# A change to a kernel

A Trainium2 kernel in raw Bass. Each change is traced through the code before it is run; then its result is given, and at the end why.

## The inputs

From the reference program:

~~~python
kernel_name = 'mk_cond_resid_d2_seqx_r4_3362b5'
~~~

The reference program's inputs, by name, type and shape:

~~~text
x: float32 [32, 64, 1024]
itok_B_8_3872: int32 [32]
itok_B_3_7: int32 [32]
L0_cond_log_dt: float32 [64]
L0_cond_C: float32 [64, 64, 2]
L0_cond_log_A_real: float32 [64, 64]
L0_cond_A_imag: float32 [64, 64]
L0_cond_D: float32 [64]
L1_cond_weight: float32 [8, 1024, 1024]
~~~

## The kernel

This version passes the check below. Parts that the changes do not touch are left out, as marked.

~~~python
import math
from contextlib import ExitStack
import concourse.bass as bass
from concourse import mybir
class Chain:
    def __init__(self, engine, semaphore):
# ... lines 7 to 24 stand in the diff
    GH = 8
    NG = H // GH
    NPAIR = GH // 2
    S = 32
    KROW = L + P
    Q = 4
    CQ = NB // Q
    SLOTS = (B + NA) // 2
    SURE = B // 2
    POS = 2 * (SLOTS + 1)
    FIELDS = 8
# ... lines 36 to 41 stand in the diff
    PI_BELOW = 3.141592
    LOG2E = 1.0 / math.log(2.0)
    LN2_HI = 0.693359375
    LN2_LO = math.log(2.0) - LN2_HI
    ctx = ExitStack()
    with ctx:
        def sem(name):
            return ctx.enter_context(nc.semaphore(name))
        def tile(where, name, shape, dt=f32):
            return where.enter_context(nc.sbuf_tensor(name, shape, dt))
        z = tile(ctx, "z", [P, H, COL])
        z_group = z[:, :, :].rearrange("p (g h) n -> p g (h n)", g=NG)
        z_pair = z[:, :, :].rearrange("p (k e) n -> p k e n", e=2)
        z_hcb = z[:, :, :].rearrange("p h (c b) -> p c h b", c=NB)
# ... lines 56 to 63 left out
        with ExitStack() as early:
            mag = tile(early, "mag", [P, 2, H, S])
            phase = tile(early, "phase", [P, 2, GH, S])
            turns = tile(early, "turns", [P, 2, GH, S], i32)
            sine = tile(early, "sine", [P, 2, GH, S])
            factor = tile(early, "factor", [P, 2, GH, S])
            swapped = tile(early, "swapped", [P, GH, S])
# ... lines 71 to 83 stand in the diff
        taken = [0]
# ... lines 85 to 93 stand in the diff
        scale2 = small_tile(2 * H, i32)
# ... lines 95 to 131 stand in the diff
        below = ctl_tile(B)
        same = ctl_tile(B)
        rank = ctl_tile(1)
        iota_a = ctl_tile(NA)
        is_a = ctl_tile(NA * B)
        count = ctl_tile(NA)
        pairs_i = ctl_tile(NA, i32)
        less = ctl_tile(NA)
        before = ctl_tile(1)
# ... lines 141 to 143 left out
        values = ctl_tile(3)
        row = ctl_tile(7 * POS)[0:1, :].rearrange("p (f n) -> p f n", f=7)
        banks = [ctx.enter_context(nc.psum_tensor(f"bank{i}", [P, 512], f32)) for i in range(6)]
        conv_ps = banks[0:NPAIR]
        k_ps = banks[4]
        table_ps = banks[5]
        slot_ps = [[banks[0], banks[1]], [banks[2], banks[3]]]
# ... lines 151 to 158 stand in the diff
        dre_ready = sem("dre_ready")
        e_ready = sem("e_ready")
        mag_ready = sem("mag_ready")
# ... lines 162 to 168 stand in the diff
        factor_ready, swap_ready = sem("factor_ready"), sem("swap_ready")
        left_ready = sem("left_ready")
        skip_ready = sem("skip_ready")
        k_made, k_out = sem("k_made"), sem("k_out")
        k_stored = sem("k_stored")
        zeros_ready, zeros_stored = sem("zeros_ready"), sem("zeros_stored")
# ... lines 175 to 181 stand in the diff
        w_used = sem("w_used")
        z_hi_ready, z_lo_ready = sem("z_hi_ready"), sem("z_lo_ready")
        out_act, out_dve = sem("out_act"), sem("out_dve")
        stored = [sem("stored0"), sem("stored1")]
        all_stored = sem("all_stored")
        NCONST = 16
        block = ctx.enter_context(nc.Block())
        def field(engine, s, f, top):
            return engine.value_load(table[0:1, bass.ds(s * FIELDS + f, 1)], min_val=0, max_val=top)
# ... lines 191 to 201 left out
        def last_slot(engine, body):
            but_two = engine.value_load(table[0:1, SLOTS * FIELDS + F_NUMBER:SLOTS * FIELDS + F_NUMBER + 1],
                                  min_val=SURE - 2, max_val=SLOTS - 2)
            odd = field(engine, SLOTS, F_ODD, 1)
            with engine.If(odd == 1):
                body(but_two, 0)
            with engine.Else():
# ... lines 209 to 228 stand in the diff
                    sp.wait_ge(x_in_sem, 16 * g)
                if not (isinstance(g, int) and g < 2):
                    sp.wait_ge(conv_done, (g - 1) * NPAIR)
                sp.dma_start(x_rev[:, bass.ds(g % 2, 1), :].rearrange("p o n -> p (o n)"),
                             x_rev_in[bass.ds(g, 1)].rearrange("o p n -> (o p) n")).then_inc(x_rev_in_sem, 16)
                sp.dma_start(z_group[:, bass.ds(g, 1), :].rearrange("p o n -> p (o n)"),
# ... lines 235 to 271 stand in the diff
                        sp.sem_inc(raw_in[q], 16)
            def store_slot(s, par):
                b0 = field(sp, s, F_B0, B - 1)
                b1 = field(sp, s, F_B1, B - 1)
                two = field(sp, s, F_TWO, 1)
                sp.wait_ge(out_act, s + 1)
                sp.wait_ge(out_dve, s + 1)
                sp.dma_start(out[bass.ds(b0, 1)].rearrange("o h n -> (o h) n"),
                             o_tile[0:H, par, :]).then_inc(stored[par], 16)
                sp.dma_start(out[bass.ds(b1, 1)].rearrange("o h n -> (o h) n"),
                             o_tile[H:P, par, :], cond=two == 1).then_inc(stored[par], 16)
# ... lines 283 to 295 left out
        def _(pool):
            chain = Chain(pool, pool_step)
# ... lines 298 to 316 left out
            chain.link(nc.gpsimd.affine_select(out=corner, in_=corner, compare_op=ALU.is_equal, fill=0.0,
                                               base=0, pattern=[[1, S]], channel_multiplier=S))
            chain.link(nc.gpsimd.memset(below, 1.0))
            chain.link(nc.gpsimd.affine_select(out=below, in_=below, compare_op=ALU.is_gt, fill=0.0,
                                               base=0, pattern=[[-1, B]], channel_multiplier=1))
            chain.link(nc.gpsimd.memset(ident[:, :], 1.0))
            chain.link(nc.gpsimd.affine_select(out=ident[:, :], in_=ident[:, :], compare_op=ALU.is_equal, fill=0.0,
# ... lines 324 to 335 stand in the diff
                chain.turn(base + PER * g)
                pool.wait_ge(factor_ready, g + 1)
                if not (isinstance(g, int) and g == 0):
                    pool.wait_ge(k_made, g)
                chain.link(nc.gpsimd.tensor_tensor(left[:, :, :], factor[:, 0, :, :],
                                                   alpha[:, bass.ds(g * GH, GH)].unsqueeze(2).to_broadcast([P, GH, S]),
                                                   ALU.mult))
                pool.wait_ge(swap_ready, 2 * (g + 1))
                chain.link(nc.gpsimd.tensor_tensor(swapped[:, :, :], swapped[:, :, :],
                                                   beta[:, bass.ds(g * GH, GH)].unsqueeze(2).to_broadcast([P, GH, S]),
                                                   ALU.mult))
                nc.gpsimd.tensor_tensor(left[:, :, :], left[:, :, :], swapped[:, :, :], ALU.add).then_inc(left_ready, 1)
                if not (isinstance(g, int) and g == 0):
# ... lines 349 to 357 stand in the diff
                                            z_pair[:, bass.ds(n, 1)].rearrange("p o e n -> p (o e n)"),
                                            mid[:, k % 2, :, :].rearrange("p e n -> p (e n)"), ALU.add).then_inc(added, 1)
            left_factor(0)
            left_factor(1)
            with pool.Fori(0, NG - 2) as g:
                left_factor(g + 2)
                add_masked(g)
            add_masked(NG - 2)
            def add_identity(s):
                for q in range(Q):
                    pool.wait_ge(raw_in[q], 16 * (s + 1))
                    for c in range(CQ * q, CQ * (q + 1)):
# ... lines 370 to 376 stand in the diff
                    add_identity(s)
                with pool.Else():
                    pool.wait_ge(diag_ready, NB * s)
                    pool.sem_inc(diag_ready, NB)
            pool.wait_ge(table_ready, 1)
            with pool.Fori(1, SLOTS) as s:
# ... lines 383 to 394 stand in the diff
                    act.wait_ge(factor_ready, g)
                nc.scalar.activation(sine[:, :, :, :].rearrange("p e h s -> p (e h s)"),
                                     phase[:, :, :, :].rearrange("p e h s -> p (e h s)"),
                                     ACT.Sin, bias=halfpi).then_inc(sine_ready, 1)
                act.wait_ge(factor_ready, g + 1)
                if not (isinstance(g, int) and g == 0):
                    act.wait_ge(left_ready, g)
                nc.scalar.copy(swapped[0:N, :, :], factor[N:P, 0, :, :]).then_inc(swap_ready, 1)
                nc.scalar.copy(swapped[N:P, :, :], factor[0:N, 0, :, :]).then_inc(swap_ready, 1)
# ... lines 404 to 413 stand in the diff
                for q in range(Q):
                    act.wait_ge(diag_ready, NB * s + CQ * (q + 1))
                    if not (isinstance(s, int) and s == 0):
                        act.wait_ge(w_used, Q * (s - 1) + q + 1)
# ... lines 418 to 431 stand in the diff
                    act.wait_ge(stored[par], 32 * t)
                nc.scalar.copy(o_tile[:, par, 0:HALF], slot_ps[par][0][:, :]).then_inc(out_act, 1)
            def slot(s, par, t):
                gather_high(s, par)
                first = field(act, s, F_FIRST, 1)
                with act.If(first == 1):
                    split_high(s)
                with act.Else():
                    act.wait_ge(w_hi_ready, Q * s)
                    act.sem_inc(w_hi_ready, Q)
                finish(s - 1, 1 - par, t - 1 + par)
            def finish_last(m, par):
                act.wait_ge(w_used, Q * (m + 2))
                act.wait_ge(stored[par], 16 * (m + (1 - par)))
# ... lines 446 to 453 stand in the diff
        def _(dve):
            v = nc.vector
            chain = Chain(dve, dve_step)
            link = chain.link
            steps = Chain(dve, angle_step)
            def expm1_parts(x, n):
                k, r, e = kint[:, 0:n], rest[:, 0:n], expm[:, 0:n]
                link(v.tensor_scalar(x, x, -87.0, 88.0, ALU.max, ALU.min))
                link(v.tensor_scalar(k, x, LOG2E, None, ALU.mult))
                link(v.scalar_tensor_tensor(r, k, -LN2_HI, x, ALU.mult, ALU.add))
                link(v.scalar_tensor_tensor(r, k, -LN2_LO, r, ALU.mult, ALU.add))
                link(v.tensor_scalar(e, r, 1.0 / math.factorial(7), None, ALU.mult))
                for d in range(6, 0, -1):
                    link(v.scalar_tensor_tensor(e, e, 1.0 / math.factorial(d), r, ALU.add, ALU.mult))
                link(v.tensor_scalar(scale2[:, 0:n], k, 127.0, float(1 << 23), ALU.add, ALU.mult))
            def reduce_angle(r, k, x, quarters, limits, last, link=link):
                if quarters is None:
                    link(v.tensor_scalar(k, x, INV_2PI, None, ALU.mult))
                else:
                    link(v.tensor_scalar(k, x, INV_2PI, quarters, ALU.mult, ALU.add))
                link(v.scalar_tensor_tensor(x, k, -TWO_PI_HI, x, ALU.mult, ALU.add))
# ... lines 475 to 488 stand in the diff
                if not (isinstance(g, int) and g == 0):
                    dve.wait_ge(sine_ready, g)
                steps.link(v.tensor_tensor(phase[:, :, :, :],
                                     phase_dim[:, bass.ds(g * GH, GH)].unsqueeze(1).unsqueeze(3).to_broadcast([P, 2, GH, S]),
                                     power.rearrange("p (e s) -> p e s", e=2).unsqueeze(2).to_broadcast([P, 2, GH, S]),
                                     ALU.mult))
                flat = [a[:, :, :, :].rearrange("p e h s -> p (e h s)") for a in (phase, turns, phase)]
# ... lines 496 to 502 stand in the diff
                                ALU.mult).then_inc(factor_ready, 1)
            def k_rows_out(g):
                dve.wait_ge(k_made, g + 1)
                dve.wait_ge(skip_ready, g + 1)
                if not (isinstance(g, int) and g == 0):
                    dve.wait_ge(k_stored, 16 * g)
                v.tensor_tensor(k_tile[:, :, :].rearrange("a h b -> a (h b)"), k_ps[0:S, 0:GH * S],
                                k_skip[:, :, :].rearrange("a h b -> a (h b)"), ALU.add).then_inc(k_out, 1)
            def mask_pair(g, k):
                n = g * NPAIR + k
                dve.wait_ge(conv_done, n + 1)
                if not (isinstance(n, int) and n < 2):
                    dve.wait_ge(added, n - 1)
                v.tensor_tensor(mid[:, k % 2, :, :], conv_ps[k][:, :].rearrange("p (e n) -> p e n", e=2),
# ... lines 517 to 547 stand in the diff
            link(v.tensor_scalar(same, ids[:, 0:B], own, None, ALU.is_equal))
            link(v.tensor_tensor(same, same, below, ALU.mult))
            link(v.reduce_sum(rank, same, AX))
            is_a3 = is_a.rearrange("p (a b) -> p a b", a=NA)
            link(v.tensor_tensor(is_a3, ids[:, 0:B].unsqueeze(1).to_broadcast([B, NA, B]),
                                 iota_a.unsqueeze(2).to_broadcast([B, NA, B]), ALU.is_equal))
            link(v.reduce_sum(count, is_a3, AX))
            link(v.tensor_scalar(pairs_i, count, 0.5, 0.25, ALU.mult, ALU.add))
            link(v.tensor_scalar(less, iota_a, own, None, ALU.is_lt))
            link(v.tensor_tensor(less, less, pairs_i, ALU.mult))
            link(v.reduce_sum(before, less, AX))
# ... lines 559 to 568 stand in the diff
            link(v_mask)
            dve.wait_ge(table_rows, 1)
            link(v.tensor_copy(row[0:1, 0:3, :], table_ps[0:1, 0:3 * POS].rearrange("p (f n) -> p f n", f=3)))
            there, batch, adapter = (row[0:1, f, :].rearrange("p (s j) -> p j s", j=2) for f in range(3))
# ... lines 573 to 583 left out
            link(v.tensor_tensor(out_t[:, F_B1, :], batch[:, 1, :], fill, ALU.add))
            link(v.tensor_tensor(out_t[:, F_FIRST, :], change, there[:, 0, :], ALU.mult))
            link(v.tensor_copy(out_t[:, F_ADAPTER, :], adapter[:, 0, :]))
            link(v.tensor_copy(out_t[:, F_TWO, :], there[:, 1, :]))
            link(v.tensor_copy(out_t[:, F_ACTIVE, :], there[:, 0, :]))
            link(v.tensor_scalar(out_t[:, F_NUMBER, ns - 1:ns], number, -2.0, None, ALU.add))
            link(v.tensor_scalar(out_t[:, F_ODD, ns - 1:ns], number, 0.5, -0.25, ALU.mult, ALU.add))
# ... lines 591 to 597 stand in the diff
                mask_pair(g, 0)
                factors(g + 2)
                mask_pair(g, 1)
                mask_pair(g, 2)
                k_rows_out(g + 2)
                mask_pair(g, 3)
            turn(0)
            with dve.Fori(1, NG - 2) as g:
                turn(g)
            for k in range(NPAIR):
                mask_pair(NG - 2, k)
            def split_low(s, q):
                dve.wait_ge(w_hi_ready, Q * s + q + 1)
# ... lines 611 to 626 stand in the diff
                    dve.wait_ge(stored[par], 32 * t)
                v.tensor_copy(o_tile[:, par, HALF:L], slot_ps[par][1][:, :]).then_inc(out_dve, 1)
            def slot(s, par, t):
                gather_low(s, par)
                first = field(dve, s, F_FIRST, 1)
                with dve.If(first == 1):
                    for q in range(Q):
                        split_low(s, q)
                with dve.Else():
                    dve.wait_ge(w_lo_ready, Q * s)
                    dve.sem_inc(w_lo_ready, Q)
                finish(s - 1, 1 - par, t - 1 + par)
            def finish_last(m, par):
# ... lines 640 to 646 stand in the diff
        def _(pe):
            mm = nc.tensor.matmul
            def k_rows_made(g):
                pe.wait_ge(left_ready, g + 1)
                if not (isinstance(g, int) and g == 0):
                    pe.wait_ge(k_out, g)
                for i in range(GH):
                    last = mm(k_ps[0:S, i * S:(i + 1) * S], left[:, i, :], factor[:, 1, i, :], start=True, stop=True)
                last.then_inc(k_made, 1)
            def convolve(g, k):
                pe.wait_ge(strip_in[k], 16 * (g + 1))
                if k == 0:
                    pe.wait_ge(x_rev_in_sem, 16 * (g + 1))
                if not (isinstance(g, int) and g == 0):
                    pe.wait_ge(masked, (g - 1) * NPAIR + k + 1)
                for e in range(2):
                    for d in range(NB):
                        col = (2 * k + e) * COL
                        last = mm(conv_ps[k][:, e * COL + d * B:(e + 1) * COL],
                                  strips[:, k, e, d * P:(d + 1) * P],
# ... lines 667 to 679 stand in the diff
                k_rows_made(g + 2)
                convolve(g, 3)
            turn(0)
            with pe.Fori(1, NG - 2) as g:
                turn(g)
            for g in (NG - 2, NG - 1):
                for k in range(NPAIR):
                    convolve(g, k)
            def slot(s, par, t):
                pe.wait_ge(z_lo_ready, 2 * (s + 1))
# ... lines 690 to 692 left out
                for q in range(Q):
                    pe.wait_ge(w_lo_ready, Q * s + q + 1)
                    for c in range(CQ * q, CQ * (q + 1)):
                        for left_, right in ((z_hi, w_hi), (z_hi, w_lo), (z_lo, w_hi)):
                            for half in range(2):
                                last = mm(slot_ps[par][half][:, :], left_[:, par, c, :],
                                          right[:, c, half * HALF:(half + 1) * HALF],
                                          start=(c == 0 and left_ is z_hi and right is w_hi),
# ... lines 701 to 706 stand in the diff
    import numpy as np
    import concourse.bacc as bacc
    from concourse import mybir as mb
    from concourse.bass_utils import run_bass_kernel_spmd
    x = np.asarray(inputs["x"])
# ... lines 712 to 730 stand in the diff
    nc = bacc.Bacc("TRN2", target_bir_lowering=False, num_devices=1)
    args = [nc.dram_tensor(f"in_{k}", v.shape, mb.dt.from_np(v.dtype), kind="ExternalInput").ap() for k, v in arrays.items()]
    out = nc.dram_tensor("out", (B, H, L), mb.dt.float32, kind="ExternalOutput").ap()
    ssm_conv_then_adapter_kernel(nc, *args, out)
    return run_bass_kernel_spmd(nc, [{f"in_{k}": v for k, v in arrays.items()}], core_ids=[0]).results[0]["out"]
~~~

## The check

Each version is built for the chip and then run in the instruction-level simulator with its race detector on. The run must end, and the outputs must be finite and agree with the reference within bounds. A version can fail by a data race, a semaphore race, a deadlock, NaN or inf, wrong values, a read of memory that it has not written, or a refusal by the build. The simulator fills memory that was never written with NaN and refuses most reads of bytes that still belong to an earlier tile. The race detector takes semaphore waits and drains, with what follows from them, as order. Queue order serves between TensorE's matmuls and transposes, except in the row-tile case below; on another engine it does not order a compute instruction's write after an earlier compute instruction's read, whatever the distance. It also counts as data races, when nothing orders them, two engines on one PSUM bank and 32-partition quadrant, reads included; two matmuls from different row tiles of one tiling mode into one bank and quadrant; and two Pool instructions in which different Q7 cores both read or both write the same 16 partitions, the cores being counted from each operand's start partition. A wait on an engine's compute instruction covers its earlier compute instructions. Most reads of SBUF or PSUM bytes last written under another tensor's name are refused, padding included.

## Change 1, to the kernel above

~~~diff
--- before.py
+++ after.py
@@ -7,18 +7,20 @@
         self.engine, self.semaphore, self.base, self.n = engine, semaphore, 0, 0
     def turn(self, base):
         self.base, self.n = base, 0
-    def link(self, instruction):
+    def mark(self, instruction):
         self.n += 1
         instruction.then_inc(self.semaphore, 1)
+    def link(self, instruction):
+        self.mark(instruction)
         self.engine.wait_ge(self.semaphore, self.base + self.n)
-def ssm_conv_then_adapter_kernel(nc, x_in, x_rev_in, ids_in, lens_in, log_dt_in, log_a_in, a_imag_in, c_in, d_in, w_in, out):
+def ssm_conv_then_adapter_kernel(nc, x_in, x_rev_in, control_in, params_in, w_in, out):
     f32, f32r, i32 = mybir.dt.float32, mybir.dt.float32r, mybir.dt.int32
     ALU = mybir.AluOpType
     ACT = mybir.ActivationFunctionType
     AX = mybir.AxisListType.X
     P = 128
     B, H, L = out.shape
-    N = a_imag_in.shape[0]
+    N = P // 2
     NA = w_in.shape[0]
     NB = L // P
     COL = NB * B
@@ -36,6 +38,7 @@
     F_B0, F_B1, F_FIRST, F_ADAPTER, F_TWO, F_ACTIVE, F_NUMBER, F_ODD = range(FIELDS)
     PEEL = 4
     HALF = L // 2
+    MAG_PARTS = ((0, 2 * GH), (2 * GH, H - 2 * GH))
     INV_2PI = 1.0 / (2.0 * math.pi)
     TWO_PI_HI = 6.28125
     TWO_PI_LO = 2.0 * math.pi - TWO_PI_HI
@@ -71,13 +74,12 @@
             left = tile(early, "left", [P, GH, S])
             k_tile = tile(early, "k_tile", [S, GH, S])
             k_skip = tile(early, "k_skip", [S, GH, S])
-            ctl = tile(early, "ctl", [B, 1024])
+            ctl = tile(early, "ctl", [P, 1024])
         w_raw = tile(ctx, "w_raw", [P, NB, L])
-        w_diag = w_raw[:, :, :].rearrange("p c n -> p (c n)")
         with ExitStack() as early:
             strips = tile(early, "strips", [P, NPAIR, 2, L])
             mid = tile(early, "mid", [P, 2, 2, COL])
-            small = tile(early, "small", [P, 36 * H])
+            small = tile(early, "small", [P, 38 * H])
         z_hi = tile(ctx, "z_hi", [P, 2, NB, P], f32r)
         z_lo = tile(ctx, "z_lo", [P, 2, NB, P], f32r)
         o_tile = tile(ctx, "o_tile", [P, 2, L])
@@ -85,9 +87,13 @@
         def small_tile(n, dt=f32, parts=P):
             v = small[0:parts, taken[0]:taken[0] + n]
             taken[0] += n
-            assert taken[0] <= 36 * H
+            assert taken[0] <= 38 * H
             return v if dt == f32 else v.bitcast(dt)
-        exponent = small_tile(2 * H)
+        params = small_tile(6 * H)
+        exponent = params[:, 0:2 * H]
+        a_im, c_ri = params[:, 2 * H:3 * H], params[:, 3 * H:5 * H]
+        c_re, c_im = c_ri[:, 0:H], c_ri[:, H:2 * H]
+        d_row = params[0:S, 5 * H:6 * H]
         kint = small_tile(2 * H, i32)
         rest = small_tile(2 * H)
         expm = small_tile(2 * H)
@@ -95,37 +101,36 @@
         scale2f = scale2.bitcast(f32)
         expd = small_tile(2 * H)
         dt_, ea = expd[:, 0:H], expd[:, H:2 * H]
-        a_im = small_tile(H)
-        c_ri = small_tile(2 * H)
-        c_re, c_im = c_ri[:, 0:H], c_ri[:, H:2 * H]
         dre = small_tile(H)
+        dre_clamped = small_tile(H)
         ang2 = small_tile(2 * H)
         dim = ang2[:, 0:H]
         phase_dim = small_tile(H)
+        angle2 = small_tile(2 * H)
         sin2 = small_tile(2 * H)
-        e_re = small_tile(H)
-        e_im = small_tile(H)
-        n_re = small_tile(H)
-        n_im = small_tile(H)
-        tmp_a = small_tile(H)
-        tmp_b = small_tile(H)
+        e_ri = small_tile(2 * H)
+        c_over_a = ang2
+        signed = c_ri
+        turned = small_tile(2 * H)
+        product = small_tile(2 * H)
+        crossed = small_tile(2 * H)
+        inverse = small_tile(H)
         alpha = small_tile(H)
         beta = small_tile(H)
-        d_row = small_tile(H, parts=S)
         power = small_tile(2 * S)
         cols = small_tile(5)
         quarter, halfpi, sign, lowest, highest = (cols[:, i:i + 1] for i in range(5))
         corner = small_tile(S, parts=S)
         t_iota = small_tile(NB)
-        lens_i = small_tile(B, i32)
-        lens = small_tile(B)
         at = [0]
-        def ctl_tile(n, dt=f32):
-            v = ctl[:, at[0]:at[0] + n]
+        def ctl_tile(n, dt=f32, parts=B):
+            v = ctl[0:parts, at[0]:at[0] + n]
             at[0] += n
             assert at[0] <= 1024
             return v if dt == f32 else v.bitcast(dt)
-        ids_i = ctl_tile(B + 1, i32)
+        control = ctl_tile(2 * B + 1, i32, P)
+        lens_i, ids_i = control[:, 0:B], control[0:B, B:2 * B + 1]
+        lens = ctl_tile(B, parts=P)
         ids = ctl_tile(B + 1)
         wrap = ctl_tile(B + 1)
         own = ids[:, B:B + 1]
@@ -151,8 +156,8 @@
         k_dram = nc.dram_tensor("k_padded", [H, KROW], f32, kind="Internal")
         k_strips = bass.AP(tensor=k_dram, offset=1, ap=[[2 * KROW, H // 2], [1, P], [KROW, 2], [1, L]])
         k_rows = k_dram[:, P:KROW].rearrange("(g h) (a b) -> g a h b", g=NG, a=S)
-        params_in = sem("params_in")
-        control_in = sem("control_in")
+        params_loaded = sem("params_loaded")
+        control_loaded = sem("control_loaded")
         x_in_sem, x_rev_in_sem = sem("x_loaded"), sem("x_rev_loaded")
         consts = sem("consts")
         dve_step, pool_step = sem("dve_step"), sem("pool_step")
@@ -162,7 +167,7 @@
         angles2 = sem("angles2")
         sin2_ready = sem("sin2_ready")
         coef_ready = sem("coef_ready")
-        ctl_ready, slots_placed = sem("ctl_ready"), sem("slots_placed")
+        slots_placed = sem("slots_placed")
         table_rows, table_ready = sem("table_rows"), sem("table_ready")
         angle_step = sem("angle_step")
         angle_ready, sine_ready = sem("angle_ready"), sem("sine_ready")
@@ -175,7 +180,8 @@
         strip_in = [sem(f"strip_in{k}") for k in range(NPAIR)]
         conv_done = sem("conv_done")
         masked = sem("masked")
-        added = sem("added")
+        added, added_last = sem("added"), sem("added_last")
+        early_hi_ready, early_lo_ready = sem("early_hi_ready"), sem("early_lo_ready")
         raw_in = [sem(f"raw_in{q}") for q in range(Q)]
         diag_ready = sem("diag_ready")
         w_hi_ready, w_lo_ready = sem("w_hi_ready"), sem("w_lo_ready")
@@ -209,20 +215,8 @@
                 body(but_two, 1)
         @block.sync
         def _(sp):
-            both = lambda ap: [(0, ap), (N, ap)]
-            for lo, src in both(a_imag_in):
-                sp.dma_start(a_im[lo:lo + N, :], src).then_inc(params_in, 16)
-            for lo, src in both(log_a_in):
-                sp.dma_start(exponent[lo:lo + N, H:2 * H], src).then_inc(params_in, 16)
-            sp.dma_start(exponent[:, 0:H], log_dt_in.to_broadcast([P, H])).then_inc(params_in, 16)
-            for e in range(2):
-                for lo, src in both(c_in[e]):
-                    sp.dma_start(c_ri[lo:lo + N, e * H:(e + 1) * H], src).then_inc(params_in, 16)
-            sp.dma_start(d_row, d_in.to_broadcast([S, H])).then_inc(params_in, 16)
-            sp.dma_start(lens_i, lens_in.to_broadcast([P, B])).then_inc(control_in, 16)
-            sp.dma_start(ids_i[:, 0:B], ids_in.to_broadcast([B, B])).then_inc(control_in, 16)
-            with nc.allow_non_contiguous_dma(reason="one id per partition"):
-                sp.dma_start(ids_i[:, B:B + 1], ids_in.rearrange("a b -> b a")).then_inc(control_in, 16)
+            sp.dma_start(params, params_in).then_inc(params_loaded, 16)
+            sp.dma_start(control, control_in).then_inc(control_loaded, 16)
             def load_x(g):
                 if not (isinstance(g, int) and g == 0):
                     sp.wait_ge(x_rev_in_sem, 16 * g)
@@ -235,37 +229,39 @@
                              x_in[bass.ds(g, 1)].rearrange("o p n -> (o p) n")).then_inc(x_in_sem, 16)
             load_x(0)
             load_x(1)
-            def load_strips(g):
+            def load_strips(g, k):
+                if not (isinstance(g, int) and g == 0):
+                    sp.wait_ge(conv_done, (g - 1) * NPAIR + k + 1)
+                sp.dma_start(strips[:, k, :, :],
+                             k_strips[bass.ds(g * NPAIR + k, 1)].rearrange("o j e m -> (o j) e m")
+                             ).then_inc(strip_in[k], 16)
+            def load_weights(s, adapter, q):
+                if not (isinstance(s, int) and s == 0):
+                    sp.wait_ge(w_lo_ready, Q * (s - 1) + q + 1)
+                sp.dma_start(w_raw[:, CQ * q:CQ * (q + 1), :].rearrange("p c n -> p (c n)"),
+                             w_in[bass.ds(adapter, 1), q].rearrange("o p n -> (o p) n")
+                             ).then_inc(raw_in[q], 16)
+            def strips_of_group(g):
                 sp.wait_ge(k_stored, 16 * (g + 1))
                 for k in range(NPAIR):
-                    if not (isinstance(g, int) and g == 0):
-                        sp.wait_ge(conv_done, (g - 1) * NPAIR + k + 1)
-                    sp.dma_start(strips[:, k, :, :],
-                                 k_strips[bass.ds(g * NPAIR + k, 1)].rearrange("o j e m -> (o j) e m")
-                                 ).then_inc(strip_in[k], 16)
-            def load_weights(s, adapter):
-                for q in range(Q):
-                    if isinstance(s, int) and s == 0:
-                        pass
-                    else:
-                        sp.wait_ge(w_lo_ready, Q * (s - 1) + q + 1)
-                    sp.dma_start(w_raw[:, CQ * q:CQ * (q + 1), :].rearrange("p c n -> p (c n)"),
-                                 w_in[bass.ds(adapter, 1), q].rearrange("o p n -> (o p) n")
-                                 ).then_inc(raw_in[q], 16)
+                    load_strips(g, k)
             sp.wait_ge(zeros_stored, 16)
-            load_strips(0)
+            strips_of_group(0)
             with sp.Fori(1, NG - 1) as g:
-                load_strips(g)
+                strips_of_group(g)
                 load_x(g + 1)
             sp.wait_ge(k_stored, 16 * NG)
             sp.wait_ge(table_ready, 1)
-            load_weights(0, field(sp, 0, F_ADAPTER, NA - 1))
-            load_strips(NG - 1)
+            first_adapter = field(sp, 0, F_ADAPTER, NA - 1)
+            for k in range(NPAIR):
+                load_strips(NG - 1, k)
+                load_weights(0, first_adapter, k)
             def weights_ahead(s):
                 first = field(sp, s, F_FIRST, 1)
                 adapter = field(sp, s, F_ADAPTER, NA - 1)
                 with sp.If(first == 1):
-                    load_weights(s, adapter)
+                    for q in range(Q):
+                        load_weights(s, adapter, q)
                 with sp.Else():
                     for q in range(Q):
                         sp.wait_ge(raw_in[q], 16 * s)
@@ -324,12 +320,13 @@
                                                base=0, pattern=[[-1, P]], channel_multiplier=1))
             constant.link(nc.gpsimd.memset(values[:, 0:1], 1.0))
             pool.wait_ge(dre_ready, 1)
-            for e in range(2):
-                nc.gpsimd.tensor_tensor(mag[:, e, :, :], dre.unsqueeze(2).to_broadcast([P, H, S]),
-                                        power[:, e * S:(e + 1) * S].unsqueeze(1).to_broadcast([P, H, S]),
+            for h, n in MAG_PARTS:
+                nc.gpsimd.tensor_tensor(mag[:, :, h:h + n, :],
+                                        dre[:, h:h + n].unsqueeze(1).unsqueeze(3).to_broadcast([P, 2, n, S]),
+                                        power.rearrange("p (e s) -> p e s", e=2).unsqueeze(2).to_broadcast([P, 2, n, S]),
                                         ALU.mult).then_inc(e_ready, 1)
-            pool.wait_ge(params_in, 16 * 10)
-            pool.wait_ge(coef_ready, 1)
+            pool.wait_ge(params_loaded, 16)
+            pool.wait_ge(coef_ready, 2)
             base = chain.n
             PER = 2
             def left_factor(g):
@@ -349,9 +346,9 @@
                     pool.wait_ge(k_out, g)
                 nc.gpsimd.tensor_tensor(k_skip[:, :, :], d_row[:, bass.ds(g * GH, GH)].unsqueeze(2).to_broadcast([S, GH, S]),
                                         corner.unsqueeze(1).to_broadcast([S, GH, S]), ALU.mult).then_inc(skip_ready, 1)
-            def add_masked(g):
+            def add_masked(g, pairs=NPAIR):
                 pool.wait_ge(x_in_sem, 16 * (g + 1))
-                for k in range(NPAIR):
+                for k in range(pairs):
                     n = g * NPAIR + k
                     pool.wait_ge(masked, n + 1)
                     nc.gpsimd.tensor_tensor(z_pair[:, bass.ds(n, 1)].rearrange("p o e n -> p (o e n)"),
@@ -370,7 +367,7 @@
                         nc.gpsimd.tensor_tensor(w_raw[:, c, c * P:(c + 1) * P], w_raw[:, c, c * P:(c + 1) * P],
                                                 ident[:, :], ALU.add).then_inc(diag_ready, 1)
             add_identity(0)
-            add_masked(NG - 1)
+            add_masked(NG - 1, NPAIR - 1)
             def slot(s):
                 first = field(pool, s, F_FIRST, 1)
                 with pool.If(first == 1):
@@ -383,12 +380,13 @@
                 slot(s)
         @block.scalar
         def _(act):
-            for e in range(2):
-                act.wait_ge(e_ready, e + 1)
-                nc.scalar.activation(mag[:, e, :, :].rearrange("p h s -> p (h s)"),
-                                     mag[:, e, :, :].rearrange("p h s -> p (h s)"), ACT.Exp).then_inc(mag_ready, 1)
+            def magnitudes(part):
+                act.wait_ge(e_ready, part + 1)
+                h, n = MAG_PARTS[part]
+                nc.scalar.activation(mag[:, :, h:h + n, :], mag[:, :, h:h + n, :], ACT.Exp).then_inc(mag_ready, 1)
+            magnitudes(0)
             act.wait_ge(angles2, 1)
-            nc.scalar.activation(sin2, rest, ACT.Sin).then_inc(sin2_ready, 1)
+            nc.scalar.activation(sin2, angle2, ACT.Sin).then_inc(sin2_ready, 1)
             def trig(g):
                 act.wait_ge(angle_ready, g + 1)
                 if not (isinstance(g, int) and g == 0):
@@ -404,10 +402,11 @@
                 act.wait_ge(k_out, g + 1)
                 act.dma_start(k_rows[g] if isinstance(g, int) else k_rows[bass.ds(g, 1)].rearrange("o a h b -> (o a) h b"),
                               k_tile[:, :, :]).then_inc(k_stored, 16)
+            trig(0)
             act.wait_ge(zeros_ready, 1)
             act.dma_start(k_dram[:, 0:P], mid[0:H, 0, 0, 0:P]).then_inc(zeros_stored, 16)
-            trig(0)
             trig(1)
+            magnitudes(1)
             with act.Fori(2, NG) as g:
                 trig(g)
             def split_high(s):
@@ -418,14 +417,16 @@
                     cs = slice(CQ * q, CQ * (q + 1))
                     nc.scalar.copy(w_hi[:, cs, :].rearrange("p c n -> p (c n)"),
                                    w_raw[:, cs, :].rearrange("p c n -> p (c n)")).then_inc(w_hi_ready, 1)
+            def high_parts(b, par, channels, done):
+                for j in range(2):
+                    nc.scalar.copy(z_hi[:, par, :, j * H + channels.start:j * H + channels.stop],
+                                   z_hcb[:, :, channels, bass.ds(b[j], 1)].rearrange("p c h o -> p c (h o)")
+                                   ).then_inc(done, 1)
             def gather_high(s, par):
                 b = [field(act, s, f, B - 1) for f in (F_B0, F_B1)]
                 if not (isinstance(s, int) and s < 2):
                     act.wait_ge(w_used, Q * (s - 1))
-                for j in range(2):
-                    nc.scalar.copy(z_hi[:, par, :, j * H:(j + 1) * H],
-                                   z_hcb[:, :, :, bass.ds(b[j], 1)].rearrange("p c h o -> p c (h o)")
-                                   ).then_inc(z_hi_ready, 1)
+                high_parts(b, par, slice(0, H), z_hi_ready)
             def finish(s, par, t):
                 act.wait_ge(w_used, Q * (s + 1))
                 if not (isinstance(t, int) and t == 0):
@@ -446,8 +447,13 @@
                 nc.scalar.copy(o_tile[:, par, 0:HALF], slot_ps[par][0][:, :]).then_inc(out_act, 1)
             split_high(0)
             act.wait_ge(table_ready, 1)
-            act.wait_ge(added, NG * NPAIR)
-            gather_high(0, 0)
+            first_slot = [field(act, 0, f, B - 1) for f in (F_B0, F_B1)]
+            act.wait_ge(added, (NG - 1) * NPAIR)
+            act.wait_ge(conv_done, (NG - 1) * NPAIR + 2)
+            high_parts(first_slot, 0, slice(0, H - GH), early_hi_ready)
+            act.wait_ge(added, NG * NPAIR - 1)
+            act.wait_ge(added_last, 1)
+            high_parts(first_slot, 0, slice(H - GH, H), z_hi_ready)
             slot_loop(act, slot)
             last_slot(act, finish_last)
         @block.vector
@@ -475,14 +481,14 @@
                 link(v.scalar_tensor_tensor(r, k, -TWO_PI_LO, x, ALU.mult, ALU.add))
                 last(v.tensor_scalar(r, r, *limits, ALU.max, ALU.min))
             v.memset(mid[0:H, 0, 0, 0:P], 0.0).then_inc(zeros_ready, 1)
-            dve.wait_ge(params_in, 16 * 10)
+            dve.wait_ge(params_loaded, 16)
             expm1_parts(exponent, 2 * H)
             link(v.scalar_tensor_tensor(expd, expm, 1.0, scale2f, ALU.add, ALU.mult))
             v.scalar_tensor_tensor(dre, ea, -1.0, dt_, ALU.mult, ALU.mult).then_inc(dre_ready, 1)
             link(v.tensor_tensor(dim, a_im, dt_, ALU.mult))
-            link(v.tensor_copy(phase_dim, dim))
+            chain.mark(v.tensor_copy(phase_dim, dim))
             link(v.tensor_scalar(ang2[:, H:2 * H], dim, 0.5, None, ALU.mult))
-            reduce_angle(rest, kint, ang2, None, (-PI_BELOW, PI_BELOW), lambda i: i.then_inc(angles2, 1))
+            reduce_angle(angle2, kint, ang2, None, (-PI_BELOW, PI_BELOW), lambda i: i.then_inc(angles2, 1))
             dve.wait_ge(consts, NCONST + 1)
             def angles(g):
                 steps.turn(4 * g)
@@ -496,7 +502,7 @@
                 reduce_angle(*flat, quarter, (lowest, highest), lambda i: i.then_inc(angle_ready, 1), steps.link)
             def factors(g):
                 dve.wait_ge(sine_ready, g + 1)
-                dve.wait_ge(mag_ready, 2)
+                dve.wait_ge(mag_ready, 1 if isinstance(g, int) and g < 2 else 2)
                 if not (isinstance(g, int) and g == 0):
                     dve.wait_ge(k_made, g)
                 v.tensor_tensor(factor[:, :, :, :], sine[:, :, :, :], mag[:, :, bass.ds(g * GH, GH), :],
@@ -517,31 +523,43 @@
                                 mask[:, :, :].rearrange("p c b -> p (c b)").unsqueeze(1).to_broadcast([P, 2, COL]),
                                 ALU.mult).then_inc(masked, 1)
             angles(0)
-            dve.wait_ge(sin2_ready, 1)
-            link(v.tensor_copy(tmp_a, dre))
-            expm1_parts(tmp_a, H)
+            def halves(t):
+                return t.rearrange("p (e h) -> p e h", e=2)
+            def both(t):
+                return t.unsqueeze(1).to_broadcast([P, 2, H])
+            c_ri2, product2, crossed2 = (halves(t) for t in (c_ri, product, crossed))
+            chain.mark(v.tensor_scalar(dre_clamped, dre, 1.0, None, ALU.mult))
+            chain.mark(v.tensor_tensor(product[:, 0:H], ea, ea, ALU.mult))
+            link(v.tensor_tensor(product[:, H:2 * H], a_im, a_im, ALU.mult))
+            link(v.tensor_tensor(inverse, product[:, 0:H], product[:, H:2 * H], ALU.add))
+            link(v.reciprocal(inverse, inverse))
+            chain.mark(v.tensor_tensor(product2, c_ri2, both(ea), ALU.mult))
+            link(v.tensor_tensor(crossed2, c_ri2, both(a_im), ALU.mult))
+            chain.mark(v.tensor_tensor(c_over_a[:, 0:H], crossed[:, H:2 * H], product[:, 0:H], ALU.subtract))
+            link(v.tensor_tensor(c_over_a[:, H:2 * H], crossed[:, 0:H], product[:, H:2 * H], ALU.add))
+            link(v.tensor_tensor(halves(c_over_a), halves(c_over_a), both(inverse), ALU.mult))
+            chain.mark(v.tensor_scalar(signed, c_over_a, sign, None, ALU.mult))
+            chain.mark(v.tensor_scalar(turned[:, 0:H], c_over_a[:, H:2 * H], -2.0, None, ALU.mult))
+            chain.mark(v.tensor_scalar(turned[:, H:2 * H], c_over_a[:, 0:H], -2.0, None, ALU.mult))
+            expm1_parts(dre_clamped, H)
             e, sc = expm[:, 0:H], scale2f[:, 0:H]
             link(v.tensor_tensor(e, e, sc, ALU.mult))
             link(v.scalar_tensor_tensor(e, sc, -1.0, e, ALU.add, ALU.add))
+            dve.wait_ge(sin2_ready, 1)
             half_sin, full_sin = sin2[:, H:2 * H], sin2[:, 0:H]
-            link(v.scalar_tensor_tensor(tmp_a, half_sin, -2.0, half_sin, ALU.mult, ALU.mult))
-            link(v.scalar_tensor_tensor(tmp_a, e, 1.0, tmp_a, ALU.add, ALU.mult))
-            link(v.tensor_tensor(e_re, e, tmp_a, ALU.add))
-            link(v.scalar_tensor_tensor(e_im, e, 1.0, full_sin, ALU.add, ALU.mult))
-            def cross(out_, a, b, c, d, op):
-                link(v.tensor_tensor(tmp_a, a, b, ALU.mult))
-                link(v.tensor_tensor(tmp_b, c, d, ALU.mult))
-                link(v.tensor_tensor(out_, tmp_a, tmp_b, op))
-            cross(n_re, c_re, e_re, c_im, e_im, ALU.subtract)
-            cross(n_im, c_re, e_im, c_im, e_re, ALU.add)
-            cross(e, ea, ea, a_im, a_im, ALU.add)
-            link(v.reciprocal(e, e))
-            cross(alpha, n_im, a_im, n_re, ea, ALU.subtract)
-            link(v.tensor_tensor(alpha, alpha, e, ALU.mult))
-            link(v.tensor_scalar(alpha, alpha, sign, None, ALU.mult))
-            cross(beta, n_im, ea, n_re, a_im, ALU.add)
-            v.scalar_tensor_tensor(beta, beta, 2.0, e, ALU.mult, ALU.mult).then_inc(coef_ready, 1)
-            dve.wait_ge(control_in, 16 * 3)
+            chain.mark(v.scalar_tensor_tensor(e_ri[:, H:2 * H], e, 1.0, full_sin, ALU.add, ALU.mult))
+            link(v.scalar_tensor_tensor(product[:, 0:H], half_sin, -2.0, half_sin, ALU.mult, ALU.mult))
+            link(v.scalar_tensor_tensor(product[:, 0:H], e, 1.0, product[:, 0:H], ALU.add, ALU.mult))
+            link(v.tensor_tensor(e_ri[:, 0:H], e, product[:, 0:H], ALU.add))
+            chain.mark(v.tensor_tensor(product, e_ri, signed, ALU.mult))
+            link(v.tensor_tensor(crossed, e_ri, turned, ALU.mult))
+            v.tensor_tensor(alpha, product[:, 0:H], product[:, H:2 * H], ALU.subtract).then_inc(coef_ready, 1)
+            v.tensor_tensor(beta, crossed[:, 0:H], crossed[:, H:2 * H], ALU.add).then_inc(coef_ready, 1)
+            factors(0)
+            angles(1)
+            factors(1)
+            k_rows_out(0)
+            dve.wait_ge(control_loaded, 16)
             link(v.tensor_scalar(wrap, ids_i, 0.0, float(NA), ALU.is_lt, ALU.mult))
             link(v.tensor_tensor(ids, ids_i, wrap, ALU.add))
             link(v.tensor_scalar(ids, ids, 0.0, NA - 1.0, ALU.max, ALU.min))
@@ -559,10 +577,7 @@
             link(v.scalar_tensor_tensor(pos, before, 2.0, rank, ALU.mult, ALU.add))
             link(v.tensor_scalar(match, iota_pos, pos, None, ALU.is_equal))
             v.tensor_copy(values[:, 2:3], own).then_inc(slots_placed, 1)
-            factors(0)
-            angles(1)
-            k_rows_out(0)
-            factors(1)
+            k_rows_out(1)
             link(v.tensor_copy(lens, lens_i))
             v_mask = v.tensor_tensor(mask[:, :, :], lens.unsqueeze(1).to_broadcast([P, NB, B]),
                                      t_iota.unsqueeze(2).to_broadcast([P, NB, B]), ALU.is_gt)
@@ -591,7 +606,6 @@
             link(v.tensor_copy(odd, out_t[:, F_ODD, ns - 1:ns]))
             link(v.scalar_tensor_tensor(out_t[:, F_ODD, ns - 1:ns], odd, -2.0, number, ALU.mult, ALU.add))
             v.memset(table[0:1, 6:7], 0).then_inc(table_ready, 1)
-            k_rows_out(1)
             dve.wait_ge(zeros_stored, 16)
             def turn(g):
                 angles(g + 2)
@@ -611,16 +625,20 @@
                 cs = slice(CQ * q, CQ * (q + 1))
                 v.tensor_tensor(w_lo[:, cs, :], w_raw[:, cs, :], w_hi[:, cs, :].bitcast(f32),
                                 ALU.subtract).then_inc(w_lo_ready, 1)
-            for k in range(NPAIR):
+            for k in range(NPAIR - 1):
                 mask_pair(NG - 1, k)
                 split_low(0, k)
+            split_low(0, NPAIR - 1)
+            def low_parts(b, par, channels, done):
+                for j in range(2):
+                    v.tensor_tensor(z_lo[:, par, :, j * H + channels.start:j * H + channels.stop],
+                                    z_hcb[:, :, channels, bass.ds(b[j], 1)].rearrange("p c h o -> p c (h o)"),
+                                    z_hi[:, par, :, j * H + channels.start:j * H + channels.stop].bitcast(f32),
+                                    ALU.subtract).then_inc(done, 1)
             def gather_low(s, par):
                 b = [field(dve, s, f, B - 1) for f in (F_B0, F_B1)]
                 dve.wait_ge(z_hi_ready, 2 * (s + 1))
-                for j in range(2):
-                    v.tensor_tensor(z_lo[:, par, :, j * H:(j + 1) * H],
-                                    z_hcb[:, :, :, bass.ds(b[j], 1)].rearrange("p c h o -> p c (h o)"),
-                                    z_hi[:, par, :, j * H:(j + 1) * H].bitcast(f32), ALU.subtract).then_inc(z_lo_ready, 1)
+                low_parts(b, par, slice(0, H), z_lo_ready)
             def finish(s, par, t):
                 dve.wait_ge(w_used, Q * (s + 1))
                 if not (isinstance(t, int) and t == 0):
@@ -640,7 +658,17 @@
                 dve.wait_ge(w_used, Q * (m + 2))
                 dve.wait_ge(stored[par], 16 * (m + (1 - par)))
                 v.tensor_copy(o_tile[:, par, HALF:L], slot_ps[par][1][:, :]).then_inc(out_dve, 1)
-            gather_low(0, 0)
+            first_slot = [field(dve, 0, f, B - 1) for f in (F_B0, F_B1)]
+            dve.wait_ge(early_hi_ready, 2)
+            low_parts(first_slot, 0, slice(0, H - GH), early_lo_ready)
+            mask_pair(NG - 1, NPAIR - 1)
+            dve.wait_ge(masked, NG * NPAIR)
+            dve.wait_ge(x_in_sem, 16 * NG)
+            last_pair = z_pair[:, H // 2 - 1, :, :].rearrange("p e n -> p (e n)")
+            v.tensor_tensor(last_pair, last_pair, mid[:, (NPAIR - 1) % 2, :, :].rearrange("p e n -> p (e n)"),
+                            ALU.add).then_inc(added_last, 1)
+            dve.wait_ge(z_hi_ready, 2)
+            low_parts(first_slot, 0, slice(H - GH, H), z_lo_ready)
             slot_loop(dve, slot)
             last_slot(dve, finish_last)
         @block.tensor
@@ -667,13 +695,13 @@
                                   x_rev[:, bass.ds(g % 2, 1), col:col + (NB - d) * B].rearrange("p o n -> p (o n)"),
                                   start=(d == 0), stop=(d == NB - 1))
                 last.then_inc(conv_done, 1)
+            k_rows_made(0)
+            k_rows_made(1)
             pe.wait_ge(consts, NCONST + 1)
             pe.wait_ge(slots_placed, 1)
             for f in range(3):
                 last = mm(table_ps[0:1, f * POS:(f + 1) * POS], values[:, f:f + 1], match, start=True, stop=True)
             last.then_inc(table_rows, 1)
-            k_rows_made(0)
-            k_rows_made(1)
             def turn(g):
                 for k in range(3):
                     convolve(g, k)
@@ -701,6 +729,7 @@
                                           stop=(c == NB - 1 and left_ is z_lo))
                     last.then_inc(w_used, 1)
             pe.wait_ge(masked, NG * NPAIR)
+            pe.wait_ge(early_lo_ready, 2)
             slot(0, 0, 0)
             slot_loop(pe, slot)
 def kernel(**inputs):
@@ -712,19 +741,17 @@
     B, H, L = x.shape
     P, GH, Q = 128, 8, 4
     NB = L // P
-    log_a = np.asarray(inputs["L0_cond_log_A_real"]).T
+    ids, lens = np.asarray(inputs["itok_B_3_7"]), np.asarray(inputs["itok_B_8_3872"])
+    log_dt, log_a, a_imag, c, d = (np.asarray(inputs["L0_cond_" + name])
+                                   for name in ("log_dt", "log_A_real", "A_imag", "C", "D"))
     w = np.asarray(inputs["L1_cond_weight"])
     NA = w.shape[0]
     arrays = {
         "x": x.reshape(B, H // GH, GH, NB, P).transpose(1, 4, 2, 3, 0).reshape(H // GH, P, GH * NB * B),
         "x_rev": x.reshape(B, H // GH, GH, NB, P)[..., ::-1].transpose(1, 4, 2, 3, 0).reshape(H // GH, P, GH * NB * B),
-        "ids": np.asarray(inputs["itok_B_3_7"])[None, :],
-        "lens": np.asarray(inputs["itok_B_8_3872"])[None, :],
-        "log_dt": np.asarray(inputs["L0_cond_log_dt"])[None, :],
-        "log_a": log_a,
-        "a_imag": np.asarray(inputs["L0_cond_A_imag"]).T,
-        "c": np.asarray(inputs["L0_cond_C"]).transpose(2, 1, 0),
-        "d": np.asarray(inputs["L0_cond_D"])[None, :],
+        "control": np.concatenate([np.tile(lens, (P, 1)), np.tile(ids, (P, 1)), np.tile(ids, P // B)[:, None]], 1),
+        "params": np.concatenate([np.tile(log_dt, (P, 1)), *(np.tile(m.T, (2, 1)) for m in (log_a, a_imag, c[..., 0], c[..., 1])),
+                                  np.tile(d, (P, 1))], 1),
         "w": w.reshape(NA, L, Q, NB // Q, P).transpose(0, 2, 4, 3, 1).reshape(NA, Q, P, NB // Q * L),
     }
     arrays = {k: np.ascontiguousarray(v) for k, v in arrays.items()}
~~~

### Trace

1. Hunks in order.
- `Chain.mark` is added: an increment with no wait. The signature takes `control_in`, `params_in`; `N = P // 2`.
- `MAG_PARTS` added; `ctl` widened to P partitions; `small` to 38*H; `w_diag` removed.
- Small tiles: `params` packs exponent, a_im, c_ri and d_row; `angle2`, `turned`, `product`, `crossed`, `inverse` are new; `c_over_a = ang2`, `signed = c_ri`. `control` packs lens and ids.
- Semaphores: `params_loaded`, `control_loaded`, `added_last`, `early_hi_ready`, `early_lo_ready`.
- Sync: two loads replace thirteen; the last strips and first weights are interleaved by k.
- Pool: mag is split by heads; waits `coef_ready` 2; `add_masked(NG - 1, NPAIR - 1)`.
- Scalar: `magnitudes(0)`, sin2, `trig(0)`, zeros, `trig(1)`, `magnitudes(1)`; first gather split into two channel ranges.
- Vector: new coefficient algebra; `factors(0)`, `angles(1)`, `factors(1)`, `k_rows_out(0)` before control work; `k_rows_out(1)` after `slots_placed`; last pair added on Vector.
- PE: `k_rows_made(0)` and `(1)` moved ahead of the table matmuls; slot 0 waits `early_lo_ready`.
- Host: arrays packed.

2. Parameter packing. The columns are log_dt, log_a, a_imag, c0, c1, d, each H wide. The kernel takes exponent from 0:2H, a_im from 2H:3H, c_ri from 3H:5H and d_row from 5H:6H. These agree. One load gives 16, and Vector and Pool wait `params_loaded` 16. The control columns are B lens, B ids, then one own id per partition; `ids_i = control[0:B, B:2 * B + 1]` matches.

3. Aliases. Does writing `c_over_a` destroy an ang2 still being read? The last reader of x in `reduce_angle` is the linked `-TWO_PI_LO` operation, so it has completed. The final clamp and Scalar's Sin use `angle2`, which `expm1_parts(dre_clamped, H)` does not touch. The marked `phase_dim` copy is covered by the following link's wait. `signed` overwrites c_ri after the linked `crossed2` product, whose wait also covers the marked `product2` reader.

4. Magnitudes. Part 0 is heads 0 to 15, both e. `factors(0)` reads heads 0:8 and `factors(1)` heads 8:16, with `mag_ready` 1; later groups wait 2. Enough for the data.

5. Coefficient algebra. The removed code gave alpha·|A|² = n_im·a_im − n_re·ea. Expanded, this is e_re·(c_im·a_im − c_re·ea) + e_im·(c_re·a_im + c_im·ea). The new code stores R = `crossed[H:2H] - product[0:H]` = c_im·a_im − c_re·ea, and J = `crossed[:, 0:H], product[:, H:2 * H], ALU.add` = c_re·a_im + c_im·ea. Then alpha = `product[:, 0:H], product[:, H:2 * H], ALU.subtract` = sign·(R·e_re − J·e_im). The old value has plus. Is beta consistent with a flip elsewhere? Old: 2(J·e_re − R·e_im). New: −2J·e_re − 2R·e_im. The J term is flipped in both, as if J were meant to carry a minus, since Im(c/A) is −J. `e_ri[:, H:2H]` still uses `full_sin` with the old sign, and the printed use of alpha and beta in `left_factor` is unchanged. So any result that got out would be wrong. Whether the run gets that far depends on the start-up order.

6. Start-up order. Which waits does the moved `factors(1)` meet? Vector's program after the coefficients:
- `factors(0)`: sine_ready ≥ 1, mag_ready ≥ 1, then factor_ready becomes 1.
- `angles(1)`: sine_ready ≥ 1, then angle_ready becomes 2.
- `factors(1)`: `dve.wait_ge(sine_ready, g + 1)`, that is 2; also k_made ≥ 1.
- `k_rows_out(0)`: k_made ≥ 1, skip_ready ≥ 1, then k_out becomes 1.

7. Scalar's program. The body of `trig(g)` waits angle_ready g+1, runs Sin (sine_ready + 1), waits factor_ready g+1, makes two swapped copies, then has `act.wait_ge(k_out, g + 1)` and the k_rows store. Is that k_out wait inside `trig`? It follows the second copy at the same indentation and uses g, and the call `trig(0)` comes after it at the outer level; so it is inside. `trig(0)` gives sine_ready 1, passes factor_ready 1, gives swap_ready 2 and stops at k_out ≥ 1.

8. Joining them. sine_ready 2 comes only from `trig(1)`, which Scalar issues after `trig(0)`. `trig(0)` needs k_out 1, which only Vector's `k_rows_out(0)` supplies, and that stands behind `factors(1)`, which needs sine_ready 2. Could another engine break the cycle? Pool: coef_ready 2, factor_ready 1 and swap_ready 2 are met, so left_ready becomes 1 and skip_ready 1. PE: `k_rows_made(0)` gives k_made 1; `k_rows_made(1)` waits for left_ready 2 and k_out 1. Neither raises sine_ready or k_out. The values freeze at sine_ready 1, k_out 0, factor_ready 1.

9. Comparison with the removed order: `factors(0)`, `angles(1)`, `k_rows_out(0)`, `factors(1)`. There k_out 1 released `trig(0)` before sine_ready 2 was needed. In steady `turn(1)`, `factors(3)` needs sine_ready 4, so `trig(2)` must have passed k_out 3, and `k_rows_out(2)` came in `turn(0)`. Only the start-up pair is inverted.

10. Remaining places. Early gather: Scalar waits added (NG−1)·NPAIR and conv_done (NG−1)·NPAIR+2 before reading channels 0 to H−GH. Pool's last-group adds touch only the last GH channels, so the ranges are disjoint. Pool makes NPAIR−1 last adds, giving added NG·NPAIR−1, and Vector gives added_last 1; both counts match. Vector's last add waits `masked` NG·NPAIR and x_in_sem 16·NG. `mask_pair(NG-1, 3)` needs added NG·NPAIR−2, which Pool reaches. None of this executes.

11. Weighing. The cycle between Vector `factors(1)` and Scalar `trig(0)` holds on every schedule, since both sides are semaphore waits in program order. It occurs before any output is stored. The sign fault in alpha and beta is real but produces no output to compare. No earlier unordered access was found in the traced code. The forecast is a hang.

Verdict before the run: it deadlocks (chance of passing: 2 in 100).

### Result

The version deadlocked.

~~~text
DeadlockException: Deadlock detected!
simulate(): machine quiescent with 5 timeline(s) still parked — deadlock:
  Core 0: DVE waits for ACT, ACT waits for DVE.
  The program has branches, so an instruction said to be still to come may never run.
  Core 0: DVE is stuck at I-2531 (EventSemaphore, just before kernel.py:508): sine_ready (Sem118) is 1 and must be >= 2. ACT I-1637 (Activation, kernel.py:394) would add 1, but comes 3 instructions after I-1632, where ACT is stuck; 1 more instruction would add to it.
  Core 0: ACT is stuck at I-1632 (DMACopy, kernel.py:403): k_out (Sem124) is 0 and must be >= 1. DVE I-2535 (TensorTensor, kernel.py:515) would add 1, but comes 3 instructions after I-2531, where DVE is stuck; 3 more instructions would add to it.
  Core 0: PE is stuck at I-3448 (EventSemaphore, just before kernel.py:682): left_ready (Sem121) is 1 and must be >= 2. PL I-1446 (TensorTensor, kernel.py:344) would add 1, but comes 4 instructions after I-1440, where PL is stuck; 1 more instruction would add to it.
  Core 0: SP is stuck at I-61 (EventSemaphore, just before kernel.py:235): zeros_stored (Sem127) is 0 and must be >= 16. ACT I-1634 (DMACopy, kernel.py:407) would add 16, but comes 1 instruction after I-1632, where ACT is stuck.
  Core 0: PL is stuck at I-1440 (EventSemaphore, just before kernel.py:337): factor_ready (Sem119) is 1 and must be >= 2. DVE I-2532 (TensorTensor, kernel.py:508) would add 1, but comes 1 instruction after I-2531, where DVE is stuck; 2 more instructions would add to it.
~~~

## Trying a fix

Step 8 found it: DVE, in `factors(1)`, needs sine_ready 2 while ACT, in `trig(0)`, needs k_out 1 from `k_rows_out(0)` behind it. PE, SP and PL follow. Step 5's sign fault, which the hang hid, is mended too: both terms in J regain their old signs.

~~~diff
--- before.py
+++ after.py
@@ -540,5 +540,5 @@
             link(v.tensor_tensor(halves(c_over_a), halves(c_over_a), both(inverse), ALU.mult))
             chain.mark(v.tensor_scalar(signed, c_over_a, sign, None, ALU.mult))
-            chain.mark(v.tensor_scalar(turned[:, 0:H], c_over_a[:, H:2 * H], -2.0, None, ALU.mult))
+            chain.mark(v.tensor_scalar(turned[:, 0:H], c_over_a[:, H:2 * H], 2.0, None, ALU.mult))
             chain.mark(v.tensor_scalar(turned[:, H:2 * H], c_over_a[:, 0:H], -2.0, None, ALU.mult))
             expm1_parts(dre_clamped, H)
@@ -554,10 +554,10 @@
             chain.mark(v.tensor_tensor(product, e_ri, signed, ALU.mult))
             link(v.tensor_tensor(crossed, e_ri, turned, ALU.mult))
-            v.tensor_tensor(alpha, product[:, 0:H], product[:, H:2 * H], ALU.subtract).then_inc(coef_ready, 1)
+            v.tensor_tensor(alpha, product[:, 0:H], product[:, H:2 * H], ALU.add).then_inc(coef_ready, 1)
             v.tensor_tensor(beta, crossed[:, 0:H], crossed[:, H:2 * H], ALU.add).then_inc(coef_ready, 1)
             factors(0)
             angles(1)
+            k_rows_out(0)
             factors(1)
-            k_rows_out(0)
             dve.wait_ge(control_loaded, 16)
             link(v.tensor_scalar(wrap, ids_i, 0.0, float(NA), ALU.is_lt, ALU.mult))
~~~

With `k_rows_out(0)` first, k_made 1 and skip_ready 1 suffice for k_out 1, so `trig(0)` ends and `trig(1)` supplies sine_ready 2. Alpha becomes sign·(R·e_re + J·e_im) and beta 2(J·e_re − R·e_im), as before the change. No count or tile size moves. The remaining risk is a race in the early gather or the reused tiles, whose layout rests partly on left-out lines; the printed waits appear to cover it. Chance of passing: 84 in 100.

The patched version failed with a data race.

~~~text
RaceCondition: Single-core race (core 0)
WRITE(w_lo) without proper synchronization with prior op READ(x_rev) which is PE instruction #564, but this WRITE is only synchronized with PE instructions through #563.
Prior Instruction I-3831 :  PE Matmult wait:S[masked]>=28 out=[dt.float32@bank3_set:[[512, 128], [1, 256]]] in=[dt.float32@x_rev_set+3584:[[4096, 128], [1, 256]], dt.float32@strips_set+6144:[[8192, 128], [1, 128]]] start_tensor_calc=True stop_tensor_calc=False tile_size=(128, 128) tile_position=(0, 0) 
Current Instruction I-2746 : DVE TensorTensor wait:S[w_hi_ready]>=4 out=[dt.float32r@w_lo_set+6144:[[8192, 128], [1, 2048]]] in=[dt.float32@w_raw_set+6144:[[8192, 128], [1, 2048]], dt.float32@w_hi_set+6144:[[8192, 128], [1, 2048]]] op=AluOpType.subtract  update:S[w_lo_ready]++1
~~~

### A second try, on top of the first

The run shows the first hang gone; a hidden race now shows. DVE I-2746 writes elements 6144 to 8191 of w_lo, the fourth quarter, so it is `split_low(0, NPAIR - 1)`. PE I-3831 reads x_rev at 3584, which is 2048 + 6·256: the odd slot, pair 3 of the last group. The two tensors evidently share bytes, though their placement is in left-out lines. The removed loop ran `mask_pair(NG - 1, 3)` first, whose conv_done wait n + 1 = NG·NPAIR covered that matmul. The change lifted the split out ahead of it, leaving PE covered only through #563, one instruction short of #564. A repair needs that conv_done wait again. Moving the whole `mask_pair` would undo the planned order, so the wait alone goes before the split. The other three splits still follow their own pair's mask.

~~~diff
--- before.py
+++ after.py
@@ -629,4 +629,5 @@
                 mask_pair(NG - 1, k)
                 split_low(0, k)
+            dve.wait_ge(conv_done, NG * NPAIR)
             split_low(0, NPAIR - 1)
             def low_parts(b, par, channels, done):
~~~

conv_done NG·NPAIR follows every x_rev read by the convolutions, so the write is ordered. PE's last convolution needs only the fourth strips and masked up to (NG−1)·NPAIR, both supplied before this wait, so no cycle forms. No count changes. The early gather after it waits for conv_done and added, and last adds touch other channels. Values in the reworked coefficients have not been compared yet, and a further hidden race is the main risk. Chance of passing: 85 in 100.

The patched version passed the check.

The pass confirms the start-up order, the conv_done wait and finite values within bounds with both sign edits; neither sign edit was tested alone, and the patched version was not run on a chip. The patch cures the faults. It gives up the overlap of the fourth split, and of Vector's early low gather behind it, with the last convolution. That x_rev and w_lo share bytes rests on left-out lines and the reported race. The first try was wrong that the printed waits appear to cover the reused tiles: none ahead of the fourth split covered the last convolution's reads of x_rev.

## Why change 1 failed

The rule comes from the code and the message: an engine parked at a wait reaches its later increments only after that wait is met. The order before the change had `k_rows_out(0)` ahead of `factors(1)`, so `trig(0)` could finish.

A chip would hang too (not run). The Trainium skill's page on debugging hangs lists an unsatisfiable set of semaphore waits as a usual cause.

The race has its own rule, taken from the check's text: a write over bytes that another engine still reads needs a wait that covers the last read. Vector's earlier waits covered only earlier convolutions, and being later in Vector's program orders nothing against PE. Before the change, the wait inside `mask_pair` for the same pair gave that order without naming it.

The trace in hindsight. Steps 6 to 8 decided it: their frozen values are those of the message. Step 7's placing of the `k_out` wait inside `trig` is borne out by the printed lines and by ACT's stop. Step 5's algebra recounts correctly, and the patched version restores both J terms; wrong values from the unmended signs were not run. Step 10's counts hold, and the patched version ran through those places. That step did not follow `split_low(0, NPAIR - 1)`, lifted ahead of the last `mask_pair`, and so left the race on reused bytes unseen until the deadlock was gone.

To carry over. When calls that wait on another engine are reordered, list each engine's waits and increments, at start-up for the first two trips. Check that no call waits for an increment which the other engine issues only after a signal, direct or through further engines, that stands later in this engine's own program. When a write is moved ahead of a call, also check whether a wait inside that call was what protected reused bytes.
